# Causal attention with distance bias, layer norms and top-1 mixture-of-experts feed-forward

A Trainium2 kernel in raw Bass, and a series of changes to it. Each change is traced through the code, then its result is given.

The kernel records steps for each engine in a `Lane`; every step may increment a semaphore, and the returned ticket is what other lanes wait for. Phase one runs attention over units of one head and one 128-row query block, with projections, transposes, output projection and router products queued as side jobs on PSUM banks 6 and 7, and operands split into high and low parts for three-product matmuls. The vector lane then picks one expert per token, gives each token a row in 19 slots of 128 rows, and the pool lane scatters the rows to the prefilled `xs_dram`. Phase two walks 16 chunks of 128 feed-forward columns, splits all four experts' weights, and lets the tensor lane select a slot's expert with a register. The results are summed in `y`, normalised and scattered back to token order.

## The inputs

The reference program's inputs, by name, type and shape:

~~~text
L0_attn_x: float32 [4, 512, 512]
L0_attn_Wq: float32 [512, 512]
L0_attn_bq: float32 [512]
L0_attn_Wk: float32 [512, 512]
L0_attn_bk: float32 [512]
L0_attn_Wv: float32 [512, 512]
L0_attn_bv: float32 [512]
L0_attn_Wo: float32 [512, 512]
L0_attn_bo: float32 [512]
L0_ffn_Wr: float32 [512, 4]
L0_ffn_br: float32 [4]
L0_ffn_Wg: float32 [4, 512, 2048]
L0_ffn_Wu: float32 [4, 512, 2048]
L0_ffn_Wd: float32 [4, 2048, 512]
~~~

## The kernel

This version passes the check below. Parts that the changes do not touch are left out, as marked.

~~~python
import math
from collections import deque
from contextlib import ExitStack
import numpy as np
import concourse.bass as bass
from concourse import mybir
F32 = mybir.dt.float32
F32R = mybir.dt.float32r
I32 = mybir.dt.int32
U32 = mybir.dt.uint32
ALU = mybir.AluOpType
ACT = mybir.ActivationFunctionType
AX_X = mybir.AxisListType.X
P = 128
NB, SEQ, D = 4, 512, 512
NH = 16
HD = D // NH
GH = P // HD
KT = D // P
QT = SEQ // P
NG = NB * (NH // GH)
GPB = NH // GH
NT = NB * QT
NE, FF = 4, 2048
NS = NT + NE - 1
NC = FF // P
ROW = D + 4
TRASH = 4095
EPS = 1e-5
MASKED = -1e30
C_FULL, C_SLOT, C_TOKEN, C_QSCALE = 0, NT, NT + NS, NT + NS + NT
N_SMALL = C_QSCALE + KT
class Signal:
    def __init__(self, ctx, nc, name):
        self.sem = ctx.enter_context(nc.semaphore(name))
        self.value = 0
class Lane:
    def __init__(self):
        self.steps = []
        self.waited = {}
    def wait(self, *tickets):
        for signal, value in tickets:
            if self.waited.get(signal, 0) < value:
                self.waited[signal] = value
                self.steps.append(lambda eng, s=signal.sem, v=value: eng.wait_ge(s, v))
    def run(self, make, signal=None, by=1):
        if signal is None:
            self.steps.append(make)
            return None
        self.steps.append(lambda eng: make(eng).then_inc(signal.sem, by))
        signal.value += by
        return (signal, signal.value)
    def emit(self, eng):
        for step in self.steps:
            step(eng)
class Map:
    def __init__(self, nc, at):
        self.nc, self.at = nc, (at + 31) // 32 * 32
    def put(self, name, shape, dtype):
        t = self.nc.alloc_sbuf_tensor_at(name, shape, dtype, offset=self.at)
        self.at += (4 * int(np.prod(shape[1:])) + 31) // 32 * 32
        return t
def slopes():
    start = 2 ** (-2 ** (-(math.log2(NH) - 3)))
    return [float(np.float32(start * start ** i)) for i in range(NH)]
def build(nc, x, Wq, bq, Wk, bk, Wv, bv, Wo, bo, Wr, br, Wg, Wu, Wd,
          c_ident, c_dist, c_before, c_small, c_qscale, out):
    SLOPE = slopes()
    xs_dram = nc.dram_tensor("xs_scratch", (NS * P, ROW), F32, kind="Internal").ap()
# ... lines 70 to 72 left out
    with ExitStack() as ctx:
        ctx.enter_context(nc.allow_non_contiguous_dma(reason="small vectors laid across partitions"))
        def signal(name):
            return Signal(ctx, nc, name)
        banks = [ctx.enter_context(nc.psum_tensor(f"bank{i}", [P, 512], F32)) for i in range(8)]
# ... lines 78 to 95 left out
        WK, WQ, WV, WO = range(4)
# ... lines 97 to 119 left out
        bias_col = p1.put("bias_col", [P, 3, GPB], F32)
        wr = p1.put("wr", [P, KT, NE], F32)
        br_row = p1.put("br_row", [P, NE], F32)
        neg_max = p1.put("neg_max", [P, 4], F32)
        row_sum = p1.put("row_sum", [P, 2, GH], F32)
        row_inv = p1.put("row_inv", [P, 2, GH], F32)
        qscale = p1.put("qscale", [P, D], F32)
        before = p1.put("before", [P, P], F32)
        ones = p1.put("ones", [P, P], F32)
        filler_row = p1.put("filler_row", [P, ROW], F32)
        assert p1.at <= nc._sbuf_addr_for_side("right"), p1.at
        s_x = [signal(f"x_loaded{i}") for i in range(2)]
        s_w = [signal(f"w_loaded{i}") for i in range(4)]
        s_const, s_const2 = signal("constants_loaded"), signal("late_constants_loaded")
        s_fill = signal("scratch_prefilled")
        s_pool = signal("pool_setup")
# ... lines 136 to 143 left out
        T = {}
        def load(dst, src, sig, lane=sp):
            return lane.run(lambda e: e.dma_start(dst, src), sig, 16)
        def load_x(b):
            return load(x_tok[:, b % 2, :, :], x_rows[b], s_x[b % 2])
        T["x", 0] = load_x(0)
        for t, src in ((ident[:, :], c_ident), (small[:, :], c_small)):
            load(t, src, s_const)
        for n, vec in enumerate((bk, bq, bv)):
            load(bias_col[:, n, :], vec.rearrange("(m p) -> p m", p=P), s_const)
        T["const"] = load(qscale[:, :], c_qscale, s_const)
        for n, W in ((WK, Wk), (WQ, Wq), (WV, Wv), (WO, Wo)):
            T["w", n] = load(w_raw[:, n, :, :], W.rearrange("(k p) n -> p k n", p=P), s_w[n])
            if n == WK:
                load(dist[:, :], c_dist, s_const2)
                load(before[:, :], c_before, s_const2)
                load(bo_row[:, :], bo.partition_broadcast(P), s_const2)
                load(br_row[:, :], br.partition_broadcast(P), s_const2)
                T["const2"] = load(wr[:, :, :], Wr.rearrange("(k p) e -> p k e", p=P), s_const2)
        T["x", 1] = load_x(1)
        pool.run(lambda e: e.memset(mhalf[:, :], -0.5), s_pool)
        pool.run(lambda e: e.memset(ones[:, :], 1.0), s_pool)
        T["zero"] = pool.run(lambda e: e.memset(filler_row[:, :], 0.0), s_pool)
        pool.wait(T["zero"])
        T["fill"] = pool.run(lambda e: e.memset(filler_row[:, D + 1:D + 2], float(TRASH)), s_pool)
        pool.wait(T["const2"])
        T["bq"] = pool.run(lambda e: e.tensor_tensor(bias_col[:, 1, :], bias_col[:, 1, :],
                                                     small[:, C_QSCALE:C_QSCALE + KT], ALU.mult), s_pool)
        pool.wait(T["w", WQ])
        for k in range(KT):
            T["wq"] = pool.run(lambda e, k=k: e.tensor_tensor(w_raw[:, WQ, k, :], w_raw[:, WQ, k, :],
                                                              qscale[:, :], ALU.mult), s_pool)
        sp.wait(T["fill"])
        for s in range(NS):
            T["scratch"] = load(xs_rows[:, s, :], filler_row[:, :], s_fill)
        def split_weight(n, hi_lane, lo_lane, need):
            hi_lane.wait(need)
            if hi_lane is act:
                T["whi", n] = act.run(lambda e: e.activation(w_hi[:, n, :, :], w_raw[:, n, :, :], ACT.Copy), s_whi)
            else:
                T["whi", n] = pool.run(lambda e: e.tensor_copy(w_hi[:, n, :, :], w_raw[:, n, :, :]), s_pool)
            lo_lane.wait(T["whi", n], need)
            sig = s_wlo if lo_lane is dve else s_pool
            T["wlo", n] = lo_lane.run(lambda e: e.tensor_tensor(
                w_lo[:, n, :, :], w_raw[:, n, :, :], w_hi[:, n, :, :].bitcast(F32), ALU.subtract), sig)
        side_banks = banks[6:8]
        side = {"n": 0, "free": [[], []], "job": None, "left": [], "bank": 0, "after": [], "later": deque()}
        queue = deque()
        def flush():
            for job, bank, done in side["after"]:
                side["free"][bank] = job["read"](side_banks[bank], done)
                side["later"].extend(job.get("later", []))
            side["after"] = []
        def flush_later(n=None):
            while side["later"] and (n is None or n > 0):
                side["later"].popleft()()
                n = None if n is None else n - 1
        def ticket(*key):
            key = key if len(key) > 1 else key[0]
            if key not in T:
                flush()
            if key not in T:
                flush_later()
            return T[key]
# ... lines 208 to 226 left out
        def queued_cost():
            return sum(c for c, _ in side["left"]) + sum(c for j in queue for c, _ in j["matmuls"])
        def transposes(src):
            return [(53, lambda e, t, j=j: e.transpose(t[:, j * P:(j + 1) * P], src(j), ident[:, :]))
                    for j in range(4)]
        def hi_lo_products(st_hi, st_lo, mv_hi, mv_lo, ns):
            steps = [(a, b, k) for k in range(KT) for a, b in ((st_hi, mv_hi), (st_lo, mv_hi), (st_hi, mv_lo))]
            return [(ns, lambda e, t, a=a, b=b, k=k, n=n: e.matmul(t[:, :], a(k), b(k), start=(n == 0),
                                                                   stop=(n == len(steps) - 1)))
                    for n, (a, b, k) in enumerate(steps)]
        def split_read(hi, lo, key, hi_wait, lo_wait):
            def read(bank, done):
                act.wait(done, *hi_wait())
                T[key + ("hi",)] = a = act.run(lambda e: e.activation(hi, bank[:, :], ACT.Copy), s_side_act)
                dve.wait(a, *lo_wait())
                T[key + ("lo",)] = b = dve.run(lambda e: e.tensor_tensor(lo, bank[:, :], hi.bitcast(F32),
                                                                         ALU.subtract), s_side_dve)
                return [a, b]
            return read
        def xT_job(b, k):
            free = (lambda: [T["VT", b * GPB - 1]]) if b else (lambda: [])
            return {"name": ("xT", b, k), "need": [("x", b), ("const",)],
                    "matmuls": transposes(lambda j: x_tok[:, b % 2, j, k * P:(k + 1) * P]),
                    "read": split_read(xT_hi[:, k, :], xT_lo[:, k, :], ("xT", b, k), free, free)}
        def project_job(kind, g):
# ... lines 252 to 255 left out
            def read(bank, done):
                if kind == "VT":
                    act.wait(done, *([T["V", g - 1]] if g else []))
                    T["vT", g] = a = act.run(lambda e: e.activation(vT[:, :], bank[:, :], ACT.Identity, bias=bias),
                                             s_side_act)
# ... lines 261 to 274 left out
        def v_job(g):
            def read(bank, done):
                src = bank[:, :].rearrange("p (j h d) -> p j h d", j=QT, h=GH)
                hi, lo = v[:, g % 2, :, :, 0:HD], v[:, g % 2, :, :, HD:2 * HD]
                free = [T["pv_group", g - 2]] if g >= 2 else []
                act.wait(done, *free)
                a = act.run(lambda e: e.activation(hi, src, ACT.Copy), s_side_act)
                dve.wait(a, *free)
                T["v", g] = d = dve.run(lambda e: e.tensor_tensor(lo, src, hi.bitcast(F32), ALU.subtract), s_side_dve)
                return [a, d]
            return {"name": ("V", g), "need": [("vT", g)],
                    "matmuls": transposes(lambda j: vT[:, j * P:(j + 1) * P]), "read": read}
        def oT_job(t):
            b, i = divmod(t, QT)
            free = (lambda: [T["OP", t - 1]]) if t else (lambda: [])
            return {"name": ("OT", t), "need": [("o", b * GPB + m, i) for m in range(GPB)],
                    "matmuls": transposes(lambda k: o_tok[:, b % 2, i, k * P:(k + 1) * P]),
                    "read": split_read(oT_hi[:, :, :].rearrange("p k n -> p (k n)"),
                                       oT_lo[:, :, :].rearrange("p k n -> p (k n)"), ("OT", t), free, free)}
        def layer_norm(src, dst, slot, sig, free=()):
            def moments():
                dve.wait(T["ln_in", slot])
                a = dve.run(lambda e: e.bn_stats(stats[:, slot % 2, :], src), sig)
                dve.wait(a)
                a = dve.run(lambda e: e.bn_aggr(mv[:, slot % 2, :], stats[:, slot % 2, :]), sig)
                pool.wait(a)
                a = pool.run(lambda e: e.tensor_scalar(rstd[:, slot % 2, 0:1], mv[:, slot % 2, 1:2], EPS, None,
                                                       ALU.add), s_side_pool)
                pool.wait(a, T["mhalf"])
                T["rstd", slot] = pool.run(lambda e: e.tensor_tensor(rstd[:, slot % 2, 1:2], rstd[:, slot % 2, 0:1],
                                                                     mhalf[:, :], ALU.pow), s_side_pool)
            def normalise():
                dve.wait(T["rstd", slot], *free)
                T["ln", slot] = dve.run(lambda e: e.tensor_scalar(
                    dst, src, mv[:, slot % 2, 0:1], rstd[:, slot % 2, 1:2], ALU.subtract, ALU.mult), sig)
            return moments, normalise
        T["mhalf"] = T["zero"]
        def o_project_job(t):
            b, i = divmod(t, QT)
            def read(bank, done):
                dve.wait(done, T["x+bo", b])
                T["ln_in", t] = T["res", t] = a = dve.run(lambda e: e.tensor_tensor(
                    res[:, :], bank[:, :], x_tok[:, b % 2, i, :], ALU.add), s_side_dve)
                return [a]
# ... lines 319 to 324 left out
        def x1T_job(t):
            def read(bank, done):
                act.wait(done, *([T["logit", t - 1]] if t else []))
                T["x1T", t] = a = act.run(lambda e: e.activation(x1T[:, :, :].rearrange("p k n -> p (k n)"),
                                                                 bank[:, :], ACT.Copy), s_side_act)
                return [a]
            return {"name": ("x1t", t), "need": [("ln", t)],
                    "matmuls": transposes(lambda k: x1[:, t, k * P:(k + 1) * P]), "read": read}
        def logit_job(t):
            def read(bank, done):
                dve.wait(done)
                T["logits", t] = a = dve.run(lambda e: e.tensor_tensor(logits[:, t, :], bank[:, 0:NE], br_row[:, :],
                                                                       ALU.add), s_side_dve)
                return [a]
            return {"name": ("logit", t), "need": [("x1T", t)],
                    "matmuls": [(107, lambda e, bank, k=k: e.matmul(bank[:, 0:NE], x1T[:, k, :], wr[:, k, :],
                                                                    start=(k == 0), stop=(k == KT - 1)))
                                for k in range(KT)], "read": read}
        units = [(g, i, h) for g in range(NG) for i in range(QT) for h in range(GH)]
        def unit_scores(u):
# ... lines 345 to 355 left out
            if i == QT - 1 and h == GH - 1:
                T["scores", g] = T["s", u]
            dve.wait(T["s", u], T["const2"])
            if u >= 2:
                dve.wait(T["exp", u - 2])
# ... lines 361 to 368 left out
            if h == 0 and g * QT + i >= 2:
                act.wait(T["inv", g * QT + i - 2])
            T["exp", u] = act.run(lambda e: e.activation(
                probs[:, u % 2, 0:width], scores[:, u % 2, 0:width], ACT.Exp, scale=-1.0,
                bias=neg_max[:, u % 4:u % 4 + 1], accum_out=row_sum[:, q2, h:h + 1]), s_exp)
        def unit_transpose(u):
# ... lines 375 to 384 left out
            hi, lo = pT_hi[:, u % 2, 0:width], pT_lo[:, u % 2, 0:width]
            free = [T["pv", u - 2]] if u >= 2 else []
            act.wait(T["pT", u], *free)
            T["pThi", u] = act.run(lambda e: e.activation(hi, bank[:, 0:width], ACT.Copy), s_pThi)
# ... lines 389 to 391 left out
        def unit_values(u):
            g, i, h = units[u]
            qi = g * QT + i
            bank = banks[4 + qi % 2]
            pe.wait(T["pTlo", u], ticket("v", g))
            if h == 0 and qi >= 2:
                pe.wait(T["pvsum", qi - 2])
            for j in range(i + 1):
                blk = slice(j * P, (j + 1) * P)
# ... lines 401 to 403 left out
                T["pv", u] = pe.run(lambda e, j=j, blk=blk: e.matmul(
                    bank[:, h * 2 * HD:h * 2 * HD + HD], pT_lo[:, u % 2, blk], v[:, g % 2, j, h, 0:HD],
                    start=False, stop=(j == i)), s_pv if j == i else None)
            if i == QT - 1 and h == GH - 1:
                T["pv_group", g] = T["pv", u]
# ... lines 409 to 411 left out
            act.wait(T["pv", u])
            if qi >= 2:
                act.wait(T["pvsum", qi - 2])
            T["pvhi", qi] = act.run(lambda e: e.activation(pv_hi[:, qi % 2, :, :], parts[:, :, 0, :], ACT.Copy), s_pvhi)
            dve.wait(T["exp", u])
            if qi >= 2:
                dve.wait(T["o", (qi - 2) // QT, (qi - 2) % QT])
            T["inv", qi] = dve.run(lambda e: e.reciprocal(row_inv[:, qi % 2, :], row_sum[:, qi % 2, :]), s_inv)
            dve.wait(T["pvhi", qi])
            T["pvsum", qi] = dve.run(lambda e: e.tensor_tensor(pv_sum[:, qi % 2, :, :], parts[:, :, 1, :],
                                                               pv_hi[:, qi % 2, :, :], ALU.add), s_pvsum)
            b, m = divmod(g, GPB)
            pool.wait(T["pvsum", qi], T["inv", qi])
            if b >= 2:
                pool.wait(ticket("OT", (b - 2) * QT + i))
            T["o", g, i] = pool.run(lambda e: e.tensor_tensor(
                o_tok[:, b % 2, i, m * P:(m + 1) * P].rearrange("p (h d) -> p h d", h=GH), pv_sum[:, qi % 2, :, :],
                row_inv[:, qi % 2, :].unsqueeze(2).to_broadcast([P, GH, HD]), ALU.mult), s_o)
        split_weight(WK, act, dve, T["w", WK])
        for k in range(KT):
            queue.append(xT_job(0, k))
        side_work(1e9)
        flush()
        queue.append(project_job("K", 0))
        T["wq_ready"] = T["wq"]
# ... lines 437 to 446 left out
        def add_bias_to_x(b):
            pool.wait(*[T["xT", b, k] for k in range(KT)])
            for j in range(QT):
                T["x+bo", b] = pool.run(lambda e, j=j: e.tensor_tensor(
                    x_tok[:, b % 2, j, :], x_tok[:, b % 2, j, :], bo_row[:, :], ALU.add), s_side_pool)
            if b + 1 < NB and b >= 1:
                pass
        add_bias_to_x(0)
        lazy = deque()
        for u in range(len(units) + 2):
            if u < len(units):
                g, i, h = units[u]
                step = i * GH + h
                if step == 0:
                    side_work(1e9 if queue else 0)
                    if g + 1 < NG:
                        for kind in ("K", "Q", "VT"):
# ... lines 464 to 502 left out
        def rt(n):
            return route[:, n, :, :]
        def r_op(make, *waits):
            dve.wait(*waits)
            t = dve.run(make, s_route)
            dve.wait(t)
            return t
        EQ, DIFF, EXPD, HOT, FREE_, RANK, TOT, SCAN_A, SCAN_B, POS, TILES, TMP = range(12)
# ... lines 511 to 517 left out
        taken = route[:, TMP, :, 0]
        r_op(lambda e: e.tensor_copy(route[:, HOT, :, 0], route[:, EQ, :, 0]))
        r_op(lambda e: e.tensor_scalar(taken, route[:, EQ, :, 0], -1.0, 1.0, ALU.mult, ALU.add))
        for j in range(1, NE):
            T["hot"] = r_op(lambda e, j=j: e.tensor_tensor(route[:, HOT, :, j], route[:, EQ, :, j], taken, ALU.mult))
            if j < NE - 1:
                r_op(lambda e, j=j: e.tensor_tensor(taken, taken, route[:, HOT, :, j], ALU.subtract))
        hot = rt(HOT).rearrange("p t e -> p (t e)")
        pe.wait(T["hot"])
        pe.run(lambda e: e.matmul(banks[0][:, 0:NT * NE], before[:, :], hot, start=True, stop=True))
        T["rank"] = pe.run(lambda e: e.matmul(banks[1][:, 0:NT * NE], ones[:, :], hot, start=True, stop=True), s_side)
        bank_te = [banks[n][:, 0:NT * NE].rearrange("p (t e) -> p t e", e=NE) for n in range(2)]
        r_op(lambda e: e.tensor_copy(rt(TOT), bank_te[1]), T["rank"])
        r_op(lambda e: e.tensor_copy(rt(SCAN_A), bank_te[1]))
        src, dst, step = SCAN_A, SCAN_B, 1
        while step < NT:
            r_op(lambda e, s=src, d=dst, n=step: e.tensor_copy(route[:, d, 0:n, :], route[:, s, 0:n, :]))
            r_op(lambda e, s=src, d=dst, n=step: e.tensor_tensor(route[:, d, n:NT, :], route[:, s, n:NT, :],
                                                                 route[:, s, 0:NT - n, :], ALU.add))
            src, dst, step = dst, src, 2 * step
        full = route[:, EQ, :, :].rearrange("p t e -> p (t e)").rearrange("p (e t) -> p e t", e=NE)
        count = route[:, src, NT - 1, :]
        r_op(lambda e: e.tensor_tensor(full, count.unsqueeze(2).to_broadcast([P, NE, NT]),
                                       small[:, C_FULL:C_FULL + NT].unsqueeze(1).to_broadcast([P, NE, NT]), ALU.is_gt))
        ends = route[:, TILES, 0, :]
        r_op(lambda e: e.tensor_reduce(ends, full, AX_X, ALU.add))
        for j in range(1, NE):
            r_op(lambda e, j=j: e.tensor_tensor(ends[:, j:j + 1], ends[:, j:j + 1], ends[:, j - 1:j], ALU.add))
        begins = route[:, TILES, 1, :]
        r_op(lambda e: e.memset(begins[:, 0:1], 0.0))
        r_op(lambda e: e.tensor_scalar(begins[:, 1:NE], ends[:, 0:NE - 1], float(P), None, ALU.mult))
        past = route[:, DIFF, :, :].rearrange("p t e -> p (t e)")[:, 0:NS * (NE - 1)].rearrange("p (s e) -> p s e", e=NE - 1)
        r_op(lambda e: e.tensor_tensor(past, small[:, C_SLOT:C_SLOT + NS].unsqueeze(2).to_broadcast([P, NS, NE - 1]),
                                       ends[:, 0:NE - 1].unsqueeze(1).to_broadcast([P, NS, NE - 1]), ALU.is_ge),
             T["expd"])
        past_sum = route[:, EQ, :, :].rearrange("p t e -> p (t e)")[:, 0:NS]
        r_op(lambda e: e.tensor_reduce(past_sum, past, AX_X, ALU.add))
        T["slot_expert"] = r_op(lambda e: e.tensor_scalar(slot_expert[:, :], past_sum, float(2 * P), None, ALU.mult))
        r_op(lambda e: e.tensor_tensor(rt(POS), rt(src), rt(TOT), ALU.subtract))
        r_op(lambda e: e.tensor_tensor(rt(POS), rt(POS), bank_te[0], ALU.add))
        r_op(lambda e: e.tensor_tensor(rt(POS), rt(POS), begins.unsqueeze(1).to_broadcast([P, NT, NE]), ALU.add))
        r_op(lambda e: e.tensor_tensor(rt(POS), rt(POS), rt(HOT), ALU.mult))
        r_op(lambda e: e.tensor_reduce(route[:, TMP, :, 0], rt(POS), AX_X, ALU.add))
        T["position"] = r_op(lambda e: e.tensor_copy(position[:, :], route[:, TMP, :, 0]))
        r_op(lambda e: e.tensor_reduce(route[:, TMP, :, 1], rt(EXPD), AX_X, ALU.add))
        r_op(lambda e: e.reciprocal(x1[:, :, D], route[:, TMP, :, 1]))
        T["rows_ready"] = r_op(lambda e: e.tensor_copy(x1[:, :, D + 1], small[:, C_TOKEN:C_TOKEN + NT]))
        r_op(lambda e: e.memset(x1[:, :, D + 2:D + 4], 0.0))
        s_scatter = signal("rows_scattered")
        pool.wait(T["position"], (s_route, s_route.value), T["scratch"])
        for t in range(NT):
            T["scattered"] = pool.run(lambda e, t=t: e.indirect_dma_start(
                out=xs_dram, out_offset=bass.IndirectOffsetOnAxis(ap=position[:, t:t + 1].bitcast(U32), axis=0),
                in_=x1[:, t, :], in_offset=None, bounds_check=NS * P - 1, oob_is_err=False), s_scatter, 16)
        p2 = Map(nc, x1_map.at)
        y = p2.put("y", [P, NS, D], F32)
        xsT_hi = p2.put("xsT_hi", [P, NS, KT, P], F32R)
        xsT_lo = p2.put("xsT_lo", [P, NS, KT, P], F32R)
        up_w = [[p2.put(f"up_{part}{k}", [P, NE, 2 * P], F32R) for k in range(KT)] for part in ("hi", "lo")]
        down_w = [p2.put(f"down_{part}", [P, NE, D], F32R) for part in ("hi", "lo")]
        NUPS = 2
        up_raw = p2.put("up_raw", [P, NUPS, KT, 2, P], F32)
        assert p2.at <= nc._sbuf_addr_for_side("right"), p2.at
        p3 = Map(nc, keep.at)
        hT_hi = p3.put("hT_hi", [P, NS, P], F32R)
        hT_lo = p3.put("hT_lo", [P, NS, P], F32R)
        silu = p3.put("silu", [P, 2, 2, P], F32)
        h_tok = p3.put("h_tok", [P, 2, 2, P], F32)
        NDS = 4
        down_raw = p3.put("down_raw", [P, NDS, D], F32)
        assert p3.at <= x1_map.at
        LN_BUFS = 4
        fin = Map(nc, up_raw_at := p2.at - 4 * NUPS * KT * 2 * P)
        out_rows_sb = [fin.put(f"out_row{n}", [P, D], F32) for n in range(LN_BUFS)]
        fin2 = Map(nc, p3.at - 4 * NDS * D)
        xs_back = [fin2.put(f"xs_back{n}", [P, D], F32) for n in range(NDS)]
        s_upraw = [signal(f"up_raw_loaded{n}") for n in range(NUPS)]
        s_downraw = [signal(f"down_raw_loaded{n}") for n in range(NDS)]
        s_rows = [signal(f"rows_loaded{n}") for n in range(5)]
        s_meta = signal("meta_loaded")
        s_token = signal("token_numbers")
        s_upw_hi, s_upw_lo = signal("up_hi"), signal("up_lo")
        s_dw_hi, s_dw_lo = signal("down_hi"), signal("down_lo")
        s_xsT, s_xsT_hi, s_xsT_lo = signal("xsT"), signal("xsT_hi_done"), signal("xsT_lo_done")
        s_up, s_silu, s_h, s_hT, s_hThi, s_hTlo = (signal(n) for n in (
            "up_products", "silu_done", "h_done", "hT_done", "hT_hi_done", "hT_lo_done"))
        s_down, s_y = signal("down_products"), signal("y_added")
        s_fin, s_rstd, s_back = signal("final_dve"), signal("final_pool"), [signal(f"xs_back{n}") for n in range(NDS)]
        s_out = [signal(f"out_written{n}") for n in range(LN_BUFS)]
        phase1_done = [T["mx"]]
        route_done = (s_route, s_route.value)
        def load_up(c, e):
            n = (c * NE + e) % NUPS
            sp.wait(*phase1_done, route_done)
            if c * NE + e >= NUPS:
                prev = c * NE + e - NUPS
                sp.wait(T["uphi", prev], T["uplo", prev])
            cols = slice(c * P, (c + 1) * P)
            for half, W in enumerate((Wg, Wu)):
                T["upraw", c * NE + e] = load(up_raw[:, n, :, half, :],
                                              W[e].rearrange("(k p) f -> p k f", p=P)[:, :, cols], s_upraw[n])
        def split_up(c, e):
            n = (c * NE + e) % NUPS
            idx = c * NE + e
            free = [T["up_chunk", c - 1]] if c else []
            for k in range(KT):
                src = up_raw[:, n, k, :, :].rearrange("p g f -> p (g f)")
                act.wait(T["upraw", idx], *free)
                T["uphi", idx] = act.run(lambda e_, k=k, src=src: e_.activation(up_w[0][k][:, e, :], src, ACT.Copy),
                                         s_upw_hi)
                lane, sig = dve, s_upw_lo
                lane.wait(T["uphi", idx], T["upraw", idx], *free)
                T["uplo", idx] = lane.run(lambda e_, k=k, src=src: e_.tensor_tensor(
                    up_w[1][k][:, e, :], src, up_w[0][k][:, e, :].bitcast(F32), ALU.subtract), sig)
        def load_down(c, e):
            idx = c * NE + e
            n = idx % NDS
            sp.wait(*phase1_done, T["scattered"])
            if idx >= NDS:
                sp.wait(T["dhi", idx - NDS], T["dlo", idx - NDS])
            T["draw", idx] = load(down_raw[:, n, :], Wd[e, c * P:(c + 1) * P, :], s_downraw[n])
        def split_down(c, e):
            idx = c * NE + e
            src = down_raw[:, idx % NDS, :]
            free = [T["down_chunk", c - 1]] if c else []
            act.wait(T["draw", idx], *free)
            T["dhi", idx] = act.run(lambda e_: e_.activation(down_w[0][:, e, :], src, ACT.Copy), s_dw_hi)
            dve.wait(T["dhi", idx], T["draw", idx], *free)
            T["dlo", idx] = dve.run(lambda e_: e_.tensor_tensor(down_w[1][:, e, :], src,
                                                                down_w[0][:, e, :].bitcast(F32), ALU.subtract), s_dw_lo)
        act.wait(*phase1_done, route_done)
        pool.wait(*phase1_done)
# ... lines 650 to 652 left out
        sp.wait(T["scattered"], route_done)
        for n, s0 in enumerate(range(0, NS, 4)):
            s1 = min(s0 + 4, NS)
            T["rows", n] = load(y[:, s0:s1, :], xs_rows[:, s0:s1, 0:D], s_rows[n])
        T["meta"] = load(meta[:, :, :], xs_rows[:, :, D:ROW], s_meta)
        for e in range(NE):
            split_up(0, e)
            if e + NUPS < NE:
                load_up(0, e + NUPS)
        for e in range(NE):
            load_down(0, e)
        def split_rows(s):
            bank = banks[4 + s % 2]
            pe.wait(T["rows", s // 4])
            if s >= 2:
                pe.wait(T["xsTlo", s - 2])
            for k in range(KT):
                T["xsT", s] = pe.run(lambda e, k=k: e.transpose(bank[:, k * P:(k + 1) * P], y[:, s, k * P:(k + 1) * P],
                                                                ident[:, :]), s_xsT if k == KT - 1 else None)
            hi = xsT_hi[:, s, :, :].rearrange("p k n -> p (k n)")
            lo = xsT_lo[:, s, :, :].rearrange("p k n -> p (k n)")
            act.wait(T["xsT", s])
            T["xsThi", s] = act.run(lambda e: e.activation(hi, bank[:, :], ACT.Copy), s_xsT_hi)
            dve.wait(T["xsThi", s])
            T["xsTlo", s] = dve.run(lambda e: e.tensor_tensor(lo, bank[:, :], hi.bitcast(F32), ALU.subtract), s_xsT_lo)
        pairs = [tuple(s for s in (s0, s0 + 1) if s < NS) for s0 in range(0, NS, 2)]
        U_BANKS, T_BANKS, D_BANKS = (0, 1, 7), (2, 3), (4, 5, 6)
        count_u = {"pair": 0, "down": 0}
        registers, at = {}, {}
        def load_offset(eng, s):
            registers[s] = eng.alloc_register(f"slot{s}_expert")
            eng.load(registers[s], slot_expert[0:1, s:s + 1])
        def take_offset(eng, s, times):
            at[0] = eng.snap(registers[s], min_val=0, max_val=(NE - 1) * 2 * P) * times
        def up_pair(c, pr):
            idx = c * len(pairs) + pr
            slots = pairs[pr]
            bank = banks[U_BANKS[idx % 3]]
            if idx >= 3:
                pe.wait(T["h", idx - 3])
            for n, s in enumerate(slots):
                if c == 0:
                    split_rows(s)
                    pe.wait(T["xsTlo", s])
                    pe.run(lambda e, s=s: load_offset(e, s))
                pe.run(lambda e, s=s: take_offset(e, s, 1))
                seq = [(a, w, k) for k in range(KT) for a, w in ((xsT_hi, 0), (xsT_lo, 0), (xsT_hi, 1))]
                for q, (a, w, k) in enumerate(seq):
                    last = q == len(seq) - 1
                    T["up", idx] = pe.run(lambda e, s=s, n=n, q=q, a=a, w=w, k=k, last=last: e.matmul(
                        bank[:, n * 2 * P:(n + 1) * 2 * P], a[:, s, k, :],
                        up_w[w][k][:, :, :].rearrange("p a f -> p (a f)")[:, bass.ds(at[0], 2 * P)],
                        start=(q == 0), stop=last), s_up if last and n == len(slots) - 1 else None)
            m = len(slots)
            gu = bank[:, 0:m * 2 * P].rearrange("p (s g f) -> p s g f", s=m, g=2)
            act.wait(T["up", idx])
            if idx >= 2:
                act.wait(T["h", idx - 2])
            T["silu", idx] = act.run(lambda e: e.activation(silu[:, idx % 2, 0:m, :], gu[:, :, 0, :], ACT.Silu), s_silu)
            dve.wait(T["silu", idx])
            if idx >= 2:
                dve.wait(T["hT", idx - 2])
            T["h", idx] = dve.run(lambda e: e.tensor_tensor(h_tok[:, idx % 2, 0:m, :], gu[:, :, 1, :],
                                                            silu[:, idx % 2, 0:m, :], ALU.mult), s_h)
        def transpose_pair(c, pr):
            idx = c * len(pairs) + pr
            slots = pairs[pr]
            m = len(slots)
            bank = banks[T_BANKS[idx % 2]]
            pe.wait(T["h", idx])
            if idx >= 2:
                pe.wait(T["hTlo", idx - 2])
            for n in range(m):
                T["hT", idx] = pe.run(lambda e, n=n: e.transpose(bank[:, n * P:(n + 1) * P], h_tok[:, idx % 2, n, :],
                                                                 ident[:, :]), s_hT if n == m - 1 else None)
            hi = hT_hi[:, slots[0]:slots[0] + m, :].rearrange("p s f -> p (s f)")
            lo = hT_lo[:, slots[0]:slots[0] + m, :].rearrange("p s f -> p (s f)")
            free = [T["down_chunk", c - 1]] if c else []
            act.wait(T["hT", idx], *free)
            T["hThi", idx] = act.run(lambda e: e.activation(hi, bank[:, 0:m * P], ACT.Copy), s_hThi)
            dve.wait(T["hThi", idx], *free)
            T["hTlo", idx] = dve.run(lambda e: e.tensor_tensor(lo, bank[:, 0:m * P], hi.bitcast(F32), ALU.subtract), s_hTlo)
        def down_slot(c, s):
            idx = c * NS + s
            bank = banks[D_BANKS[idx % 3]]
            pe.wait(T["hTlo", c * len(pairs) + s // 2])
            if idx >= 3:
                pe.wait(T["y", idx - 3])
            pe.run(lambda e: take_offset(e, s, D // (2 * P)))
            for q, (a, w) in enumerate(((hT_hi, 0), (hT_lo, 0), (hT_hi, 1))):
                T["down", idx] = pe.run(lambda e, q=q, a=a, w=w: e.matmul(
                    bank[:, :], a[:, s, :], down_w[w][:, :, :].rearrange("p a f -> p (a f)")[:, bass.ds(at[0], D)],
                    start=(q == 0), stop=(q == 2)), s_down if q == 2 else None)
            dve.wait(T["down", idx])
            if c == 0:
                T["y", idx] = dve.run(lambda e: e.tensor_copy(y[:, s, :], bank[:, :]), s_y)
            else:
                dve.wait(T["y", idx - NS])
                T["y", idx] = dve.run(lambda e: e.tensor_tensor(y[:, s, :], bank[:, :], y[:, s, :], ALU.add), s_y)
        def final_moments(s):
            nb = s % NDS
            sp.wait(*[T["dlo", NC * NE - 1]])
            if s >= NDS:
                sp.wait(T["res2", s - NDS])
            T["back", s] = load(xs_back[nb][:, :], xs_rows[:, s, 0:D], s_back[nb])
            dve.wait(T["back", s], T["y", (NC - 1) * NS + s], T["meta"])
            T["res2", s] = dve.run(lambda e: e.scalar_tensor_tensor(
                y[:, s, :], y[:, s, :], meta[:, s, 0:1], xs_back[nb][:, :], ALU.mult, ALU.add), s_fin)
            T["ln_in", ("f", s)] = T["res2", s]
            dve.wait(T["res2", s])
# ... lines 763 to 767 left out
            pool.wait(a)
            a = pool.run(lambda e: e.tensor_scalar(rstd[:, s % 2, 0:1], mv[:, s % 2, 1:2], EPS, None, ALU.add), s_rstd)
            pool.wait(a)
            T["frstd", s] = pool.run(lambda e: e.tensor_tensor(rstd[:, s % 2, 1:2], rstd[:, s % 2, 0:1],
                                                               mhalf[:, :], ALU.pow), s_rstd)
        def final_store(s):
            n = s % LN_BUFS
            dve.wait(T["frstd", s], T["uplo", NC * NE - 1])
            if s >= LN_BUFS:
                dve.wait(T["stored", s - LN_BUFS])
            T["fln", s] = dve.run(lambda e: e.tensor_scalar(
                out_rows_sb[n][:, :], y[:, s, :], mv[:, s % 2, 0:1], rstd[:, s % 2, 1:2], ALU.subtract, ALU.mult), s_fin)
            pool.wait(T["fln", s], T["token"])
            T["stored", s] = pool.run(lambda e: e.indirect_dma_start(
                out=out_rows, out_offset=bass.IndirectOffsetOnAxis(ap=token[:, s:s + 1].bitcast(U32), axis=0),
                in_=out_rows_sb[n][:, :], in_offset=None, bounds_check=NT * P - 1, oob_is_err=False), s_out[n], 16)
        for c in range(NC):
# ... lines 785 to 820 left out
_INS = ["x", "Wq", "bq", "Wk", "bk", "Wv", "bv", "Wo", "bo"]
_FFN = ["Wr", "br", "Wg", "Wu", "Wd"]
# ... lines 823 to 839 left out
def kernel(**inputs):
# ... lines 841 to 845 left out
    for name, a in named + list(constants().items()):
        a = np.ascontiguousarray(a)
        arrays[f"in_{name}_dram"] = a
        args.append(nc.dram_tensor(f"in_{name}_dram", a.shape, mybir.dt.from_np(a.dtype), kind="ExternalInput").ap())
    out = nc.dram_tensor("out_dram", (NB, SEQ, D), F32, kind="ExternalOutput").ap()
# ... lines 851 to 854 left out
~~~

## The check

Each version is built for the chip and then run in the instruction-level simulator with its race detector on. The run must end, and the outputs must be finite and agree with the reference within bounds. A version can fail by a data race (a PSUM bank conflict among them), a semaphore race, a deadlock, NaN or inf, wrong values, a read of memory that it has not written, or a refusal by the build. The simulator fills memory that was never written with NaN and refuses most reads of bytes that still belong to an earlier tile.

## Change 1, to the kernel above

~~~diff
--- before.py
+++ after.py
@@ -155,11 +155,11 @@
         for n, W in ((WK, Wk), (WQ, Wq), (WV, Wv), (WO, Wo)):
             T["w", n] = load(w_raw[:, n, :, :], W.rearrange("(k p) n -> p k n", p=P), s_w[n])
             if n == WK:
-                load(dist[:, :], c_dist, s_const2)
-                load(before[:, :], c_before, s_const2)
-                load(bo_row[:, :], bo.partition_broadcast(P), s_const2)
-                load(br_row[:, :], br.partition_broadcast(P), s_const2)
-                T["const2"] = load(wr[:, :, :], Wr.rearrange("(k p) e -> p k e", p=P), s_const2)
+                load(dist[:, :], c_dist, s_const)
+                load(before[:, :], c_before, s_const)
+                load(bo_row[:, :], bo.partition_broadcast(P), s_const)
+                load(br_row[:, :], br.partition_broadcast(P), s_const)
+                T["const2"] = load(wr[:, :, :], Wr.rearrange("(k p) e -> p k e", p=P), s_const)
         T["x", 1] = load_x(1)
         pool.run(lambda e: e.memset(mhalf[:, :], -0.5), s_pool)
         pool.run(lambda e: e.memset(ones[:, :], 1.0), s_pool)
~~~

The five late constant loads, into `dist`, `before`, `bo_row`, `br_row` and `wr`, now increment `s_const` instead of `s_const2`. Two things are to be checked: whether `s_const` reaching the value in `T["const"]` proves that `ident`, `small`, `bias_col` and `qscale` have fully landed, and whether the value in `T["const2"]` covers all five late loads for every reader of their buffers.

Up to `T["const"]`, `sp` issues six loads on `s_const`: `ident`, `small`, three rows of `bias_col`, and `qscale`. Each adds 16, so that ticket is 96. The `WK` load and the five late loads follow with no wait between them, and the late ones add 80 to the same semaphore. `xT_job` needs `("const",)`, and its transposes read `ident[:, :]`.

The Trainium skill's page "DMA: Bandwidth & Descriptors" states that the engines serving a DMA finish independently and that a later DMA's increments can fill an earlier one's count. With nine engines through all eleven loads the count is 9 × 11 = 99, while seven engines still owe their rows of `ident`. The tensor lane's wait for 96 passes on unlanded data, which is a semaphore race.

`T["const2"]` is 11 × 16 = 176, the sum of all increments, so it covers the late loads. `pool.wait(T["const2"])` and `dve.wait(T["s", u], T["const2"])` use it, and the tensor lane reads `before` and `wr` behind later vector results.

Verdict: it fails with a semaphore race.

Result: the version failed with a semaphore race.

~~~text
SemaphoreRace: PE (I-4179) waits for semaphore $106 constants_loaded >= 96, which can be met by SP (I-126) (incremented it to 16), SP (I-127) (incremented it to 32), SP (I-128) (incremented it to 48), SP (I-129) (incremented it to 64), SP (I-130) (incremented it to 80), SP (I-131) (incremented it to 96) and also by SP (I-131) (incremented it to 96), SP (I-133) (incremented it to 112), SP (I-134) (incremented it to 128), SP (I-135) (incremented it to 144), SP (I-136) (incremented it to 160), SP (I-137) (incremented it to 176): on hardware the wait may pass after either.
~~~

## Change 2, to the kernel above

~~~diff
--- before.py
+++ after.py
@@ -552,7 +552,7 @@
              T["expd"])
         past_sum = route[:, EQ, :, :].rearrange("p t e -> p (t e)")[:, 0:NS]
         r_op(lambda e: e.tensor_reduce(past_sum, past, AX_X, ALU.add))
-        T["slot_expert"] = r_op(lambda e: e.tensor_scalar(slot_expert[:, :], past_sum, float(2 * P), None, ALU.mult))
+        T["slot_expert"] = r_op(lambda e: e.tensor_copy(slot_expert[:, :], past_sum))
         r_op(lambda e: e.tensor_tensor(rt(POS), rt(src), rt(TOT), ALU.subtract))
         r_op(lambda e: e.tensor_tensor(rt(POS), rt(POS), bank_te[0], ALU.add))
         r_op(lambda e: e.tensor_tensor(rt(POS), rt(POS), begins.unsqueeze(1).to_broadcast([P, NT, NE]), ALU.add))
@@ -662,7 +662,7 @@
         for e in range(NE):
             load_down(0, e)
         def split_rows(s):
-            bank = banks[4 + s % 2]
+            bank = banks[2 + s % 2]
             pe.wait(T["rows", s // 4])
             if s >= 2:
                 pe.wait(T["xsTlo", s - 2])
@@ -678,12 +678,9 @@
         pairs = [tuple(s for s in (s0, s0 + 1) if s < NS) for s0 in range(0, NS, 2)]
         U_BANKS, T_BANKS, D_BANKS = (0, 1, 7), (2, 3), (4, 5, 6)
         count_u = {"pair": 0, "down": 0}
-        registers, at = {}, {}
-        def load_offset(eng, s):
-            registers[s] = eng.alloc_register(f"slot{s}_expert")
-            eng.load(registers[s], slot_expert[0:1, s:s + 1])
-        def take_offset(eng, s, times):
-            at[0] = eng.snap(registers[s], min_val=0, max_val=(NE - 1) * 2 * P) * times
+        expert_reg = {}
+        def load_experts(eng, s):
+            expert_reg[s] = eng.value_load(slot_expert[0:1, s:s + 1], min_val=0, max_val=NE - 1)
         def up_pair(c, pr):
             idx = c * len(pairs) + pr
             slots = pairs[pr]
@@ -694,14 +691,14 @@
                 if c == 0:
                     split_rows(s)
                     pe.wait(T["xsTlo", s])
-                    pe.run(lambda e, s=s: load_offset(e, s))
-                pe.run(lambda e, s=s: take_offset(e, s, 1))
+                if c == 0:
+                    pe.run(lambda e, s=s: load_experts(e, s))
                 seq = [(a, w, k) for k in range(KT) for a, w in ((xsT_hi, 0), (xsT_lo, 0), (xsT_hi, 1))]
                 for q, (a, w, k) in enumerate(seq):
                     last = q == len(seq) - 1
                     T["up", idx] = pe.run(lambda e, s=s, n=n, q=q, a=a, w=w, k=k, last=last: e.matmul(
                         bank[:, n * 2 * P:(n + 1) * 2 * P], a[:, s, k, :],
-                        up_w[w][k][:, :, :].rearrange("p a f -> p (a f)")[:, bass.ds(at[0], 2 * P)],
+                        up_w[w][k][:, bass.ds(expert_reg[s], 1), :].rearrange("p a f -> p (a f)"),
                         start=(q == 0), stop=last), s_up if last and n == len(slots) - 1 else None)
             m = len(slots)
             gu = bank[:, 0:m * 2 * P].rearrange("p (s g f) -> p s g f", s=m, g=2)
@@ -738,10 +735,9 @@
             pe.wait(T["hTlo", c * len(pairs) + s // 2])
             if idx >= 3:
                 pe.wait(T["y", idx - 3])
-            pe.run(lambda e: take_offset(e, s, D // (2 * P)))
             for q, (a, w) in enumerate(((hT_hi, 0), (hT_lo, 0), (hT_hi, 1))):
                 T["down", idx] = pe.run(lambda e, q=q, a=a, w=w: e.matmul(
-                    bank[:, :], a[:, s, :], down_w[w][:, :, :].rearrange("p a f -> p (a f)")[:, bass.ds(at[0], D)],
+                    bank[:, :], a[:, s, :], down_w[w][:, bass.ds(expert_reg[s], 1), :].rearrange("p a f -> p (a f)"),
                     start=(q == 0), stop=(q == 2)), s_down if q == 2 else None)
             dve.wait(T["down", idx])
             if c == 0:
~~~

`slot_expert` now holds bare expert numbers, which `load_experts` reads once per slot to index `up_w` and `down_w`, and `split_rows` moves from banks 4 and 5 to 2 and 3. Two things are to be checked: whether each `expert_reg[s]` selects the right expert's weights in every chunk, and whether `split_rows` writes a bank only after `transpose_pair`'s `hThi` and `hTlo` reads of it finish.

`past` has NE - 1 = 3 columns, so `past_sum` is the expert number, 0 to 3. `load_experts` runs once per slot while `c` is 0, behind `pe.wait(T["xsTlo", s])`, and later chunks reuse `expert_reg[s]`. `bass.ds(expert_reg[s], 1)` picks one expert's 256 columns of `up_w` or 512 of `down_w`, so the selection is right.

`split_rows` now writes bank 2 for even `s`, and `T_BANKS[0]` is also bank 2. `transpose_pair(0, 0)` needs `T["h", 0]`, and `up_pair(0, 2)` needs its ticket in `dve.wait(T["hT", idx - 2])`, so it is queued between `up_pair(0, 0)` and `up_pair(0, 2)`. The next even slot, 2 or 4, goes to bank 2 after waits for `T["rows", s // 4]` and `T["xsTlo", s - 2]`, a subtraction queued before pair 0's `hThi` and `hTlo`.

No `down_slot`, whose wait for `hTlo` would order this, stands between them: in the passing kernel `split_rows` shares banks 4 and 5 with `D_BANKS` and has no wait for `y`, so that order would race there. The tensor lane can therefore overwrite bank 2 while the scalar lane's `hThi` reads it. The Trainium skill's page "PSUM — Partial Sum Buffer" says the hardware does not arbitrate such an access: a data race.

Verdict: it fails with a data race.

Result: the version failed with a data race.

~~~text
PsumBankConflict: PSUM bank conflict (core 0): Activation READ(bank2) and the earlier PE WRITE(bank2) both use PSUM bank 2, partitions 0-31, and nothing orders them: the earlier instruction is PE instruction #3848 and engine Activation is only synchronized with PE instructions through #3844. Two engines may not access one 2048-byte PSUM bank within the same 32-partition quadrant at the same time, reads included and whether or not their bytes overlap (here partitions 0-127 on PE and 0-127 on Activation): the bank is one single-ported RAM per partition and the hardware does not arbitrate. On trn2 the NEFF runs to completion and NRT reports TRAINIUM_NC_ERROR_TYPE_PSUM_COLLISION (NRT_EXEC_COMPLETED_WITH_ERR, code 1004), a colliding read can return corrupted data and a colliding Activation or DVE write is mostly dropped; measured for every pairing of a PE write, an Activation read or write and a DVE read or write in one block, clean across quadrants and across banks. Order the two with a semaphore wait, or put them on different banks. (neuron-cc's scheduler fences such pairs, in a pass concourse does not run; Tile serializes the accesses to each PSUM bank.)
[cut]
~~~

## Change 3, to the kernel above

~~~diff
--- before.py
+++ after.py
@@ -421,7 +421,7 @@
             T["pvsum", qi] = dve.run(lambda e: e.tensor_tensor(pv_sum[:, qi % 2, :, :], parts[:, :, 1, :],
                                                                pv_hi[:, qi % 2, :, :], ALU.add), s_pvsum)
             b, m = divmod(g, GPB)
-            pool.wait(T["pvsum", qi], T["inv", qi])
+            pool.wait(T["pvsum", qi], T["inv", qi], T["scratch"])
             if b >= 2:
                 pool.wait(ticket("OT", (b - 2) * QT + i))
             T["o", g, i] = pool.run(lambda e: e.tensor_tensor(
~~~

The pool lane now also waits for `T["scratch"]`, the prefill of `xs_dram`, before each multiply into `o_tok`. Two things are to be checked: whether the `xs_rows` prefill loads on `sp` can all complete without any pool step queued behind the new wait, and whether the row scatter still follows all `NS` prefill loads when `Lane.wait` drops its later, repeated wait on `s_fill`.

On `sp`, the first two loads of `x` and those of the constants and the attention weights stand ahead of the prefill with no waits among them, and `sp.wait(T["fill"])` is the one wait before the 19 loads of `xs_rows`. `T["fill"]` is the pool lane's fourth memset, queued ahead of `pool.wait(T["const2"])`. The pool steps between it and the first multiply into `o_tok` include the `bq` and `wq` products, which wait for `T["const2"]` and `T["w", WQ]`, loads issued on `sp` before the prefill. The prefill thus depends on a pool step in front of the new wait and on none behind it, so no circle forms.

Each prefill load adds 16 to `s_fill`, so `T["scratch"]` is 19 × 16 = 304, the whole sum, reached only when all 19 have landed. The first multiply emits this wait and `self.waited` keeps 304, so later waits for it emit nothing. The scatter's `indirect_dma_start` is issued from the same lane, behind that emitted wait, and the count never falls. It still follows every prefill load, and its waits for `T["position"]` and `s_route` remain.

Verdict: it passes the check.

Result: the version passed the check.

## Change 4, to the kernel above

~~~diff
--- before.py
+++ after.py
@@ -596,6 +596,7 @@
         s_rows = [signal(f"rows_loaded{n}") for n in range(5)]
         s_meta = signal("meta_loaded")
         s_token = signal("token_numbers")
+        s_upw_lo_pool = signal("up_lo_by_pool")
         s_upw_hi, s_upw_lo = signal("up_hi"), signal("up_lo")
         s_dw_hi, s_dw_lo = signal("down_hi"), signal("down_lo")
         s_xsT, s_xsT_hi, s_xsT_lo = signal("xsT"), signal("xsT_hi_done"), signal("xsT_lo_done")
@@ -625,7 +626,7 @@
                 act.wait(T["upraw", idx], *free)
                 T["uphi", idx] = act.run(lambda e_, k=k, src=src: e_.activation(up_w[0][k][:, e, :], src, ACT.Copy),
                                          s_upw_hi)
-                lane, sig = dve, s_upw_lo
+                lane, sig = (dve, s_upw_lo) if e == 0 else (pool, s_upw_lo_pool)
                 lane.wait(T["uphi", idx], T["upraw", idx], *free)
                 T["uplo", idx] = lane.run(lambda e_, k=k, src=src: e_.tensor_tensor(
                     up_w[1][k][:, e, :], src, up_w[0][k][:, e, :].bitcast(F32), ALU.subtract), sig)
~~~

The subtraction that writes `up_w[1]` stays on the vector lane for expert 0 and moves to the pool lane, with semaphore `s_upw_lo_pool`, for the other experts. Two things are to be checked: whether the tensor lane's waits before reading `up_w[1]` cover both `s_upw_lo` and `s_upw_lo_pool`, and whether `load_up` and `final_store` overwrite `up_raw` bytes only after both lanes' reads of them.

The tensor lane reads `up_w[1]` in `up_pair`, where its waits name `T["h", idx - 3]`, `T["rows", s // 4]` and `T["xsTlo", s]`. The `xsTlo` subtraction runs on the vector lane, queued behind chunk 0's `split_up` calls. The Trainium skill's page "TensorE: Matmul & The Clock Gate" calls the scalar and vector queues strict FIFO, so `xsTlo` covers expert 0's write there.

For the pool's writes the chain is longer. `xsTlo` waits for `xsThi`, queued on the scalar lane behind `uphi` 3, which waits for the load that `sp` issues after `T["uplo", 1]`. That covers expert 1. Loads 2 and 3 wait for `uplo` 0 and 1, so this chain never reaches `uplo` 2 or 3. A slot of expert 2 can be multiplied before the pool has written those columns: a data race.

At `up_raw`, `load_up` waits for `T["uphi", prev]` and `T["uplo", prev]`, whichever lane made the latter. `final_store` waits for `T["uplo", NC * NE - 1]`, the pool's last subtraction, behind its read of the other buffer. Both overwrites are ordered.

Verdict: it fails with a data race.

Result: the version failed with a data race.

~~~text
RaceCondition: Single-core race (core 0)
READ(up_lo0_102) without proper synchronization with prior op WRITE(up_lo0_102) which is Pool instruction #149, but this READ is only synchronized with Pool instructions through #148.
Prior Instruction I-1014 :  PL TensorTensor wait:S[up_raw_loaded0]>=64 out=[dt.float32r@up_lo0_102_set+512:[[1024, 128], [1, 256]]] in=[dt.float32@up_raw_108_set:[[2048, 128], [1, 256]], dt.float32@up_hi0_98_set+512:[[1024, 128], [1, 256]]] op=AluOpType.subtract  update:S[up_lo_by_pool]++1
Current Instruction I-9923 :  PE Matmult out=[dt.float32@bank7_set:[[512, 128], [1, 256]]] in=[dt.float32r@up_lo0_102_set:R[PE_tmp_9921][[1024, 128], [1, 256]], dt.float32r@xsT_hi_96_set+2048:[[9728, 128], [1, 128]]] start_tensor_calc=False stop_tensor_calc=False tile_size=(128, 128) tile_position=(0, 0) 
~~~

## Change 5, to the kernel above

~~~diff
--- before.py
+++ after.py
@@ -552,7 +552,7 @@
              T["expd"])
         past_sum = route[:, EQ, :, :].rearrange("p t e -> p (t e)")[:, 0:NS]
         r_op(lambda e: e.tensor_reduce(past_sum, past, AX_X, ALU.add))
-        T["slot_expert"] = r_op(lambda e: e.tensor_scalar(slot_expert[:, :], past_sum, float(2 * P), None, ALU.mult))
+        T["slot_expert"] = r_op(lambda e: e.tensor_copy(slot_expert[:, :], past_sum))
         r_op(lambda e: e.tensor_tensor(rt(POS), rt(src), rt(TOT), ALU.subtract))
         r_op(lambda e: e.tensor_tensor(rt(POS), rt(POS), bank_te[0], ALU.add))
         r_op(lambda e: e.tensor_tensor(rt(POS), rt(POS), begins.unsqueeze(1).to_broadcast([P, NT, NE]), ALU.add))
~~~

`slot_expert` is now filled by a plain copy of `past_sum`, without the multiplication by `2 * P`. Two things are to be checked: whether `past_sum` reaches `slot_expert` as the integer that `load_offset` expects, and whether `take_offset` turns that value into the element offset at which the chosen expert's columns start in the flattened `up_w` and `down_w`.

`past` compares each slot number with `ends[:, 0:NE - 1]`, giving three columns of zeros and ones, so `past_sum` is a whole number from 0 to 3: the slot's expert. The copy writes that number to `slot_expert`, and `load_offset` loads one word per slot into a register. The value lies within the `snap` bounds 0 and (NE - 1) * 2 * P = 768, so the load itself is well formed and nothing refuses it.

`take_offset` multiplies the register by `times`: 1 in `up_pair`, and D // (2 * P) = 2 in `down_slot`. In the flattened `up_w`, expert e starts at column 256e, and in `down_w` at 512e. The register now yields e and 2e. For expert 3, `bass.ds(at[0], 2 * P)` covers columns 3 to 258 where 768 to 1023 are meant, and `bass.ds(at[0], D)` covers 6 to 517 where 1536 to 2047 are meant.

Slots of experts 1 to 3 are thus multiplied by mostly expert 0's weights, shifted so that gate and up columns also slip. Only expert 0's slots are right, so the output has wrong values.

Verdict: it gives wrong values.

Result: the version gave wrong values.

~~~text
output 0 (4, 512, 512): relative error 6.248e-02 (under 2e-2 is asked for); farthest at (3, 166, 304): -2.4095234870910645 for -2.8799057006835938
~~~
